# A change to a kernel

A Trainium2 kernel in raw Bass. Each change is traced through the code before it is run; then its result is given, and at the end why.

## The inputs

From the reference program:

~~~python
kernel_name = 'mk_dlrm_tower_d1_rec_r8_20a897'
~~~

The reference program's inputs, by name, type and shape:

~~~text
r_dense_features: float32 [512, 128]
ids: int32 [512, 26]
tbl_0: float32 [12500, 128]
tbl_1: float32 [1250, 128]
tbl_2: float32 [125000, 128]
tbl_3: float32 [12500, 128]
tbl_4: float32 [1250, 128]
tbl_5: float32 [1000, 128]
tbl_6: float32 [12500, 128]
tbl_7: float32 [1250, 128]
tbl_8: float32 [1250, 128]
tbl_9: float32 [12500, 128]
tbl_10: float32 [12500, 128]
tbl_11: float32 [1000, 128]
tbl_12: float32 [1000, 128]
tbl_13: float32 [1000, 128]
tbl_14: float32 [1250, 128]
tbl_15: float32 [12500, 128]
tbl_16: float32 [1250, 128]
tbl_17: float32 [12500, 128]
tbl_18: float32 [12500, 128]
tbl_19: float32 [1250, 128]
tbl_20: float32 [1000, 128]
tbl_21: float32 [1250, 128]
tbl_22: float32 [1250, 128]
tbl_23: float32 [1250, 128]
tbl_24: float32 [1000, 128]
tbl_25: float32 [1000, 128]
W_top1: float32 [607, 512]
b_top1: float32 [512]
W_top2: float32 [512, 256]
b_top2: float32 [256]
W_top3: float32 [256, 1]
~~~

## The kernel

This version passes the check below.

~~~python
import concourse.bass as bass
from concourse import mybir
from contextlib import ExitStack
P = 128
F = 26
NF = F + 1
SLOT = 32
T = 4
SH = NF // 2
ROWS = NF + SH
ZF = 9
ZT = NF // ZF
ZP = ZF * SH
QB = 4
TABLE_ROWS = [12500, 1250, 125000, 12500, 1250, 1000, 12500, 1250, 1250, 12500, 12500, 1000, 1000, 1000,
              1250, 12500, 1250, 12500, 12500, 1250, 1000, 1250, 1250, 1250, 1000, 1000]
NP = 8
PICKED = sorted(range(F), key=lambda f: TABLE_ROWS[f])[:NP]
GATHERED = [f for f in range(F) if f not in PICKED]
NGA = len(GATHERED)
SLOTS = GATHERED + [F] + PICKED
OP = 125
CH = [TABLE_ROWS[f] // OP for f in PICKED]
MAXCH = max(CH)
ACT_BLOCKS = 1
WARM = 20
BUF = 3
RING = 12
NG = -(-(NGA + 1) // QB)
H1, H2 = 512, 256
def dlrm_kernel(nc, x, ids, ids_picked, tables, w_pairs, w_dense, b1, w2, b2, w3, out):
    fp32, fp32r, i32 = mybir.dt.float32, mybir.dt.float32r, mybir.dt.int32
    ALU, ACT = mybir.AluOpType, mybir.ActivationFunctionType
    with ExitStack() as ctx:
        def sb(name, shape, dt=fp32):
            return ctx.enter_context(nc.sbuf_tensor(name, shape, dt))
        def ps(name, shape):
            return ctx.enter_context(nc.psum_tensor(name, shape, fp32))
        def sem(name):
            return ctx.enter_context(nc.semaphore(name))
        idx = sb("idx", [P, T, F], i32)
        rows = sb("rows", [P, 2, NGA, P])
        idp = sb("idp", [OP, BUF, T, P], i32)
        key = sb("key", [OP, len(set(CH)), MAXCH])
        keyi = sb("keyi", [OP, len(set(CH)), MAXCH], i32)
        raw = sb("raw", [OP, BUF, MAXCH, P])
        hi = sb("hi", [OP, 2, MAXCH, P], fp32r)
        lo = sb("lo", [OP, 2, MAXCH, P], fp32r)
        dist = sb("dist", [OP, T * P])
        hot = sb("hot", [OP, RING, T * P], fp32r)
        dense = sb("dense", [P, T, P])
        ET = sb("ET", [P, T, SLOT, P // SLOT, SLOT])
        xT = sb("xT", [P, T, P])
        S = sb("S", [P, 2, NF, SLOT])
        G = sb("G", [P, ROWS, SLOT])
        z = sb("z", [P, 2, NF, SH])
        zT = sb("zT", [P, 2, ZT, P])
        h1T = sb("h1T", [P, H1 // P, P])
        h2 = sb("h2", [P, H2])
        h2w = sb("h2w", [P, H2])
        y = sb("y", [P, T])
        wp = sb("wp", [P, ZT, H1])
        wd = sb("wd", [P, 2, H1])
        wds = sb("wds", [P, H1])
        w2s = sb("w2s", [P, H1 // P, H2])
        b2s = sb("b2s", [P, H2])
        w3s = sb("w3s", [P, H2])
        zero = sb("zero", [P, P])
        ident = sb("ident", [P, P])
        TP = [ps(f"TP{i}", [P, QB, P]) for i in range(2)]
        GP = [ps(f"GP{i}", [P, 2, 512]) for i in range(2)]
        PL = ps("PL", [P, H1])
        PM = ps("PM", [P, 512])
        s_ids, s_x, s_wp, s_wd, s_w2, s_bw = (sem(n) for n in ("s_ids", "s_x", "s_wp", "s_wd", "s_w2", "s_bw"))
        s_gath = [[sem(f"s_gath{t}_{n}") for n in range(NG)] for t in range(T)]
        s_zero = sem("s_zero")
        s_ident = sem("s_ident")
        s_fill = sem("s_fill")
        s_wds = sem("s_wds")
        s_tp = sem("s_tp")
        s_et = sem("s_et")
        s_key = sem("s_key")
        s_raw = [[sem(f"s_raw{b}"), sem(f"s_idp{b}")] for b in range(BUF)]
        s_hi = sem("s_hi")
        s_lo = sem("s_lo")
        s_hot = [sem("s_hot0"), sem("s_hot1")]
        s_dist = sem("s_dist")
        s_used = sem("s_used")
        s_pc = sem("s_pc")
        s_gram = sem("s_gram")
        s_sa = sem("s_sa")
        s_sv = sem("s_sv")
        s_g = sem("s_g")
        s_zp = sem("s_zp")
        s_z = sem("s_z")
        s_zc = sem("s_zc")
        s_l1 = sem("s_l1")
        s_h1 = sem("s_h1")
        s_l2 = sem("s_l2")
        s_h2 = sem("s_h2")
        s_y = sem("s_y")
        s_out = sem("s_out")
        block = ctx.enter_context(nc.Block())
        PB = [PL, PM]
        def slots(n):
            return range(QB * n, min(QB * n + QB, NGA + 1))
        def used(j):
            return sum(CH[:j])
        def builder(j, c):
            return 0 if c >= CH[j] - ACT_BLOCKS else 1
        def built(e, j, c):
            return sum(len([b for b in range(CH[i]) if builder(i, b) == e and (i < j or b <= c)]) for i in range(j + 1))
        def kind(j):
            return sorted(set(CH)).index(CH[j])
        def banks(t, m):
            first = NG * (t + 1)
            if not 0 <= t < T - 1:
                return range(0)
            ends = [first + 2, first + 4, first + NG, first + NG] if t == 0 else \
                [first + 1, first + 2, first + 3, first + NG]
            return range(max(ends[m - 1] if m else first, NP - 1), ends[m])
        def circular():
            return bass.AP(G[:, :, :].tensor, G[:, :, :].offset + SLOT,
                           [list(G[:, :, :].ap[0]), [SLOT + 1, NF], [SLOT, SH]])
        def load_table(queue, j):
            queue.dma_start(raw[:, j % BUF, 0:CH[j], :],
                            tables[PICKED[j]].rearrange("(p c) d -> p c d", p=OP)).then_inc(s_raw[j % BUF][0], 16)
        def load_ids(queue, j):
            queue.dma_start(idp[:, j % BUF, :, :].rearrange("k t p -> k (t p)"),
                            ids_picked[j:j + 1, :, :].rearrange("a t p -> a (t p)").to_broadcast([OP, T * P])
                            ).then_inc(s_raw[j % BUF][1], 16)
        @block.sync
        def _(sp):
            sp.dma_start(idx[:, :, :], ids.rearrange("(p t) f -> p t f", t=T)).then_inc(s_ids, 16)
            def load_picked(j):
                if j >= BUF:
                    sp.wait_ge(s_lo, j - BUF + 1)
                if j >= 1:
                    load_table(sp, j)
                if j >= BUF:
                    for e in range(2):
                        sp.wait_ge(s_hot[e], built(e, j - BUF, CH[j - BUF] - 1))
                load_ids(sp, j)
            for j in range(BUF):
                load_picked(j)
            sp.dma_start(dense[:, :, :], x.rearrange("(p t) d -> p t d", t=T)).then_inc(s_x, 16)
            sp.dma_start(wd[:, :, :], w_dense.rearrange("a k n -> k a n")).then_inc(s_wd, 16)
            sp.dma_start(wp[0:ZP, :, :], w_pairs.rearrange("i k n -> k i n")).then_inc(s_wp, 16)
            sp.dma_start(wp[ZP:ZP + 1, ZT - 1, :], b1.rearrange("(a n) -> a n", a=1)).then_inc(s_wp, 16)
            sp.dma_start(w2s[:, :, :], w2.rearrange("(c k) n -> k c n", k=P)).then_inc(s_w2, 16)
            sp.dma_start(b2s[:, :], b2.rearrange("(a n) -> a n", a=1).to_broadcast([P, H2])).then_inc(s_bw, 16)
            sp.dma_start(w3s[:, :], w3.rearrange("n a -> a n").to_broadcast([P, H2])).then_inc(s_bw, 16)
            for j in range(BUF, NP):
                load_picked(j)
            sp.wait_ge(s_y, T)
            sp.dma_start(out.rearrange("(p t) a -> p (t a)", t=T), y[:, :]).then_inc(s_out, 16)
            sp.wait_ge(s_out, 16)
        @block.gpsimd
        def _(pool):
            nc.gpsimd.memset(zero[:, :], 0.0).then_inc(s_zero, 1)
            pool.wait_ge(s_zero, 1)
            nc.gpsimd.affine_select(out=ident[:, :], in_=zero[:, :], compare_op=ALU.not_equal, fill=1.0,
                                    base=0, pattern=[[-1, P]], channel_multiplier=1).then_inc(s_ident, 1)
            for k, ch in enumerate(sorted(set(CH))):
                nc.gpsimd.iota(keyi[:, k, :], pattern=[[1, MAXCH]], base=0, channel_multiplier=ch).then_inc(s_key, 1)
            pool.wait_ge(s_ids, 16)
            for t in range(T):
                for k, f in enumerate(GATHERED):
                    if t >= 2 and k % QB == 0:
                        pool.wait_ge(s_tp, NG * (t - 2) + k // QB + 1)
                    pool.indirect_dma_start(
                        out=rows[:, t % 2, k, :], out_offset=None, in_=tables[f],
                        in_offset=bass.IndirectOffsetOnAxis(ap=idx[:, t, f:f + 1], axis=0),
                    ).then_inc(s_gath[t][k // QB], 16)
        def copy_features(eng, copy, i):
            t, n = i // NG, i % NG
            eng.wait_ge(s_tp, i + 1)
            fs = slots(n)
            if fs[-1] == NGA:
                copy(xT[:, t, :], TP[i % 2][:, len(fs) - 1, :])
            copy(ET[:, t, :, :, fs[0]:fs[-1] + 1].rearrange("d r q f -> d f q r"),
                 TP[i % 2][:, 0:len(fs), :].rearrange("d f (q r) -> d f q r", r=SLOT)).then_inc(s_et, 1)
        def copy_products(eng, copy, done, t, m, quadrants):
            if t >= 2 and m == 0:
                eng.wait_ge(s_g, 2 * (t - 1))
            k = 4 * t + m
            eng.wait_ge(s_gram, k + 1)
            for j in quadrants:
                q = slice(SLOT * j, SLOT * (j + 1))
                src = GP[k % 2][q, :, 0:16 * NF].rearrange("p b (r c) -> p b r c", r=4)[:, :, :, NF * j:NF * (j + 1)]
                dst = S[q, t % 2, :, 8 * m:8 * m + 8].rearrange("p g (b r) -> p b r g", b=2)
                last = copy(dst, src)
            last.then_inc(done, 1)
        @block.scalar
        def _(act):
            def copy(dst, src):
                return nc.scalar.activation(dst, src, ACT.Copy)
            def pairs(t):
                act.wait_ge(s_z, t + 1)
                if t == 0:
                    act.wait_ge(s_fill, 1)
                if t >= 2:
                    act.wait_ge(s_l1, t - 1)
                copy(zT[0:ZP, t % 2, :, :], PM[0:ZP, 0:ZT * P].rearrange("k (i p) -> k i p", i=ZT)).then_inc(s_zc, 1)
            def relu1(t):
                act.wait_ge(s_l1, t + 1)
                if t >= 1:
                    act.wait_ge(s_l2, t)
                nc.scalar.activation(h1T[:, :, :].rearrange("k c p -> k (c p)"), PL[:, :], ACT.Relu).then_inc(s_h1, 1)
            def split_hi(j):
                act.wait_ge(s_raw[j % BUF][0], 16 * (j // BUF + 1))
                if j >= 2:
                    act.wait_ge(s_used, used(j - 1))
                copy(hi[:, j % 2, 0:CH[j], :], raw[:, j % BUF, 0:CH[j], :]).then_inc(s_hi, 1)
            def picked(j):
                act.wait_ge(s_used, used(j + 1))
                copy(ET[:, :, :, :, NGA + 1 + j].rearrange("d t r q -> d t q r"),
                     PB[j % 2][:, :].rearrange("d (t q r) -> d t q r", t=T, r=SLOT)).then_inc(s_pc, 1)
            def one_hot(j):
                act.wait_ge(s_raw[j % BUF][1], 16 * (j // BUF + 1))
                if j == 0:
                    act.wait_ge(s_key, len(set(CH)) + 1)
                for c in range(CH[j]):
                    q = used(j) + c
                    if builder(j, c) != 0:
                        continue
                    b = built(0, j, c)
                    if b > 1:
                        act.wait_ge(s_hot[0], b - 1)
                    nc.scalar.activation(dist[:, :], idp[:, j % BUF, :, :].rearrange("k t p -> k (t p)"), ACT.Abs,
                                         bias=key[:, kind(j), c:c + 1], scale=-1.0).then_inc(s_dist, 1)
                    act.wait_ge(s_dist, b)
                    if q >= RING:
                        act.wait_ge(s_used, q - RING + 1)
                    nc.scalar.activation(hot[:, q % RING, :], dist[:, :], ACT.Relu,
                                         bias=1.0, scale=-1.0).then_inc(s_hot[0], 1)
            load_table(act, 0)
            split_hi(0)
            one_hot(0)
            for j in range(NP):
                if j + 1 < NP:
                    split_hi(j + 1)
                    one_hot(j + 1)
                if j == 0:
                    nc.scalar.memzero(ET[:, :, :, :, NF:SLOT]).then_inc(s_fill, 1)
                picked(j)
                if j >= 1:
                    copy_features(act, copy, j - 1)
            for t in range(T):
                for m in range(4):
                    copy_products(act, copy, s_sa, t, m, (0, 1))
                    if t >= 1 and m == 1:
                        pairs(t - 1)
                    if t >= 1 and m == (3 if t == T - 1 else 2):
                        relu1(t - 1)
                    for i in banks(t, m):
                        copy_features(act, copy, i)
            pairs(T - 1)
            relu1(T - 1)
        @block.vector
        def _(dve):
            def copy(dst, src):
                return nc.vector.tensor_copy(dst, src)
            def swap(t):
                dve.wait_ge(s_sa, 4 * (t + 1))
                dve.wait_ge(s_sv, 4 * (t + 1))
                if t >= 1:
                    dve.wait_ge(s_zp, t)
                nc.vector.transpose(G[:, 0:NF, :], S[:, t % 2, :, :]).then_inc(s_g, 1)
                nc.vector.transpose(G[:, NF:ROWS, :], S[:, t % 2, 0:SH, :]).then_inc(s_g, 1)
                dve.wait_ge(s_g, 2 * (t + 1))
                if t >= 2:
                    dve.wait_ge(s_z, t - 1)
                copy(z[:, t % 2, :, :], circular()).then_inc(s_zp, 1)
            def score(t):
                dve.wait_ge(s_l2, t + 1)
                if t == 0:
                    dve.wait_ge(s_bw, 32)
                if t >= 1:
                    dve.wait_ge(s_y, t)
                nc.vector.tensor_tensor(h2[:, :], PM[:, 0:H2], b2s[:, :], ALU.add).then_inc(s_h2, 1)
                dve.wait_ge(s_h2, t + 1)
                nc.vector.scalar_tensor_tensor(out=h2w[:, :], in0=h2[:, :], scalar=0.0, in1=w3s[:, :],
                                               op0=ALU.max, op1=ALU.mult,
                                               accum_out=y[:, t:t + 1]).then_inc(s_y, 1)
            def split_lo(j):
                dve.wait_ge(s_hi, j + 1)
                if j >= 2:
                    dve.wait_ge(s_used, used(j - 1))
                nc.vector.tensor_tensor(lo[:, j % 2, 0:CH[j], :], raw[:, j % BUF, 0:CH[j], :],
                                        hi[:, j % 2, 0:CH[j], :].bitcast(fp32), ALU.subtract).then_inc(s_lo, 1)
            def one_hot(j):
                dve.wait_ge(s_raw[j % BUF][1], 16 * (j // BUF + 1))
                for c in range(CH[j]):
                    q = used(j) + c
                    if builder(j, c) != 1:
                        continue
                    if q >= RING:
                        dve.wait_ge(s_used, q - RING + 1)
                    nc.vector.tensor_scalar(hot[:, q % RING, :], idp[:, j % BUF, :, :].rearrange("k t p -> k (t p)"),
                                            key[:, kind(j), c:c + 1], None, ALU.is_equal).then_inc(s_hot[1], 1)
            nc.vector.memset(zT[:, :, :, :], 1.0).then_inc(s_fill, 1)
            dve.wait_ge(s_key, len(set(CH)))
            copy(key[:, :, :], keyi[:, :, :]).then_inc(s_key, 1)
            dve.wait_ge(s_key, len(set(CH)) + 1)
            for j in range(NP):
                one_hot(j)
                split_lo(j)
            dve.wait_ge(s_wd, 16)
            nc.vector.tensor_tensor(wds[:, :], wd[:, 0, :], wd[:, 1, :], ALU.add).then_inc(s_wds, 1)
            for t in range(T + 1):
                if t < T:
                    for m in range(4):
                        copy_products(dve, copy, s_sv, t, m, (2, 3))
                    swap(t)
                if t >= 1:
                    score(t - 1)
        @block.tensor
        def _(pe):
            def look_up(j):
                if j >= 2:
                    pe.wait_ge(s_pc, j - 1)
                for c in range(CH[j]):
                    if c == 0:
                        pe.wait_ge(s_hi, j + 1)
                    pe.wait_ge(s_hot[builder(j, c)], built(builder(j, c), j, c))
                    nc.tensor.matmul(PB[j % 2][:, :], hi[:, j % 2, c, :], hot[:, (used(j) + c) % RING, :],
                                     start=c == 0, stop=False)
                for c in range(CH[j]):
                    if c == 0:
                        pe.wait_ge(s_lo, j + 1)
                    nc.tensor.matmul(PB[j % 2][:, :], lo[:, j % 2, c, :], hot[:, (used(j) + c) % RING, :],
                                     start=False, stop=c == CH[j] - 1).then_inc(s_used, 1)
            def transposes(i):
                t, n = i // NG, i % NG
                fs = slots(n)
                pe.wait_ge(s_gath[t][n], 16 * len([f for f in fs if f < NGA]))
                if i >= 2:
                    pe.wait_ge(s_et, i - 1)
                if i == NG - 1:
                    pe.wait_ge(s_x, 16)
                for k, f in enumerate(fs):
                    src = rows[:, t % 2, f, :] if f < NGA else dense[:, t, :]
                    last = nc.tensor.transpose(TP[i % 2][:, k, :], src, ident[:, :])
                last.then_inc(s_tp, 1)
            def products(t, m):
                if m == 0:
                    pe.wait_ge(s_et, NG * (t + 1))
                    if t == 0:
                        pe.wait_ge(s_pc, NP)
                        pe.wait_ge(s_fill, 2)
                k = 4 * t + m
                if k >= 2:
                    pe.wait_ge(s_sa, k - 1)
                    pe.wait_ge(s_sv, k - 1)
                for r in range(8 * m, 8 * m + 8):
                    four = ET[:, t, r, :, :]
                    c = 4 * NF * (r % 4)
                    last = nc.tensor.matmul(GP[k % 2][:, (r // 4) % 2, c:c + 4 * NF], four, four[:, :, 0:NF],
                                            start=True, stop=True)
                last.then_inc(s_gram, 1)
            def pair_transposes(t):
                pe.wait_ge(s_zp, t + 1)
                if t >= 1:
                    pe.wait_ge(s_h2, min(t, T - 2))
                for i in range(ZT):
                    last = nc.tensor.transpose(PM[0:ZP, P * i:P * (i + 1)], z[:, t % 2, ZF * i:ZF * (i + 1), :], ident[:, :])
                last.then_inc(s_z, 1)
            def layer1(t):
                if t == 0:
                    pe.wait_ge(s_wds, 1)
                    pe.wait_ge(s_wp, 32)
                if t >= 1:
                    pe.wait_ge(s_h1, t)
                pe.wait_ge(s_zc, t + 1)
                for n in range(0, H1, P):
                    nc.tensor.matmul(PL[:, n:n + P], wds[:, n:n + P], xT[:, t, :], start=True, stop=False)
                    for i in range(ZT):
                        k = ZP + (i == ZT - 1)
                        last = nc.tensor.matmul(PL[:, n:n + P], wp[0:k, i, n:n + P], zT[0:k, t % 2, i, :],
                                                start=False, stop=i == ZT - 1)
                last.then_inc(s_l1, 1)
            def layer2(t):
                if t == 0:
                    pe.wait_ge(s_w2, 16)
                pe.wait_ge(s_zc, t + 2 if t == T - 2 else t + 1)
                if t == T - 1:
                    pe.wait_ge(s_h2, t)
                pe.wait_ge(s_h1, t + 1)
                for c in range(H1 // P):
                    last = nc.tensor.matmul(PM[:, 0:H2], h1T[:, c, :], w2s[:, c, :],
                                            start=c == 0, stop=c == H1 // P - 1)
                last.then_inc(s_l2, 1)
            pe.wait_ge(s_ident, 1)
            for k in range(WARM):
                nc.tensor.transpose(PL[:, 0:P], ident[:, :], ident[:, :])
            for j in range(NP):
                look_up(j)
                if j >= 1:
                    transposes(j - 1)
            for t in range(T):
                for m in range(4):
                    products(t, m)
                    if t >= 1 and m == 1:
                        pair_transposes(t - 1)
                    if t >= 1 and m == (3 if t == T - 1 else 2):
                        layer1(t - 1)
                    for i in banks(t, m):
                        transposes(i)
                if 1 <= t < T - 1:
                    layer2(t - 1)
            pair_transposes(T - 1)
            layer2(T - 2)
            layer1(T - 1)
            layer2(T - 1)
def pair_rows():
    order = []
    for i in range(NF):
        for s in range(1, SH + 1):
            a, b = sorted((SLOTS[i], SLOTS[(i + s) % NF]))
            if b == F:
                order.append(P + a)
            else:
                order.append(P + F + a * F - a * (a + 1) // 2 + b - a - 1)
    return order
def kernel(**inputs):
    import numpy as np
    import concourse.bacc as bacc
    from concourse import mybir as mb
    from concourse.bass_utils import run_bass_kernel_spmd
    w1 = np.asarray(inputs["W_top1"])
    arrays = {name: np.ascontiguousarray(a) for name, a in inputs.items() if name != "W_top1"}
    arrays["w_pairs"] = np.ascontiguousarray(w1[pair_rows()].reshape(ZT, ZP, H1))
    arrays["w_dense"] = np.ascontiguousarray(np.stack([w1[0:P], w1[-P:]]))
    arrays["ids_picked"] = np.ascontiguousarray(arrays["ids"].reshape(P, T, F)[:, :, PICKED].transpose(2, 1, 0))
    nc = bacc.Bacc("TRN2", target_bir_lowering=False, num_devices=1)
    ap = {name: nc.dram_tensor("in_" + name, a.shape, mb.dt.from_np(a.dtype), kind="ExternalInput").ap()
          for name, a in arrays.items()}
    batch = arrays["ids"].shape[0]
    out = nc.dram_tensor("out_0", (batch, 1), mb.dt.float32, kind="ExternalOutput").ap()
    dlrm_kernel(nc, ap["r_dense_features"], ap["ids"], ap["ids_picked"], [ap[f"tbl_{f}"] for f in range(F)],
                ap["w_pairs"], ap["w_dense"], ap["b_top1"], ap["W_top2"], ap["b_top2"], ap["W_top3"], out)
    r = run_bass_kernel_spmd(nc, [{"in_" + name: a for name, a in arrays.items()}], core_ids=[0])
    return r.results[0]["out_0"]
~~~

## The check

Each version is built for the chip and then run in the instruction-level simulator with its race detector on. The run must end, and the outputs must be finite and agree with the reference within bounds. A version can fail by a data race, a semaphore race, a deadlock, NaN or inf, wrong values, a read of memory that it has not written, or a refusal by the build. The simulator fills memory that was never written with NaN and refuses most reads of bytes that still belong to an earlier tile.

## Change 1, to the kernel above

~~~diff
--- before.py
+++ after.py
@@ -5,6 +5,7 @@
 F = 26
 NF = F + 1
 SLOT = 32
+NC = NF + 1
 T = 4
 SH = NF // 2
 ROWS = NF + SH
@@ -23,6 +24,7 @@
 CH = [TABLE_ROWS[f] // OP for f in PICKED]
 MAXCH = max(CH)
 ACT_BLOCKS = 1
+SPLIT = (2, 3)
 WARM = 20
 BUF = 3
 RING = 12
@@ -49,10 +51,15 @@
         dist = sb("dist", [OP, T * P])
         hot = sb("hot", [OP, RING, T * P], fp32r)
         dense = sb("dense", [P, T, P])
-        ET = sb("ET", [P, T, SLOT, P // SLOT, SLOT])
+        ET = [None] * T
+        for t in range(2):
+            with nc.sbuf_tensor(f"ET{t}", [P, SLOT, P // SLOT, SLOT], fp32) as ET[t]:
+                pass
+            ET[t + 2] = sb(f"ET{t + 2}", [P, SLOT, 2, P // SLOT, SLOT], fp32r)
+        later = sb("later", [P, T - 2, SLOT, P // SLOT, NP])
         xT = sb("xT", [P, T, P])
         S = sb("S", [P, 2, NF, SLOT])
-        G = sb("G", [P, ROWS, SLOT])
+        G = sb("G", [P, ROWS, ROWS])
         z = sb("z", [P, 2, NF, SH])
         zT = sb("zT", [P, 2, ZT, P])
         h1T = sb("h1T", [P, H1 // P, P])
@@ -87,7 +94,11 @@
         s_dist = sem("s_dist")
         s_used = sem("s_used")
         s_pc = sem("s_pc")
+        s_el = sem("s_el")
+        s_ph = sem("s_ph")
+        s_pl = sem("s_pl")
         s_gram = sem("s_gram")
+        s_wrap = sem("s_wrap")
         s_sa = sem("s_sa")
         s_sv = sem("s_sv")
         s_g = sem("s_g")
@@ -119,9 +130,18 @@
             ends = [first + 2, first + 4, first + NG, first + NG] if t == 0 else \
                 [first + 1, first + 2, first + 3, first + NG]
             return range(max(ends[m - 1] if m else first, NP - 1), ends[m])
-        def circular():
-            return bass.AP(G[:, :, :].tensor, G[:, :, :].offset + SLOT,
-                           [list(G[:, :, :].ap[0]), [SLOT + 1, NF], [SLOT, SH]])
+        def circular(step):
+            return bass.AP(G[:, :, :].tensor, G[:, :, :].offset + step,
+                           [list(G[:, :, :].ap[0]), [ROWS + 1, NF], [step, SH]])
+        def steps(t):
+            return 8 if t in SPLIT else 4
+        def steps_to(t):
+            return sum(steps(i) for i in range(t))
+        def quarter(t, m):
+            n = steps(t) // 4
+            return range(n * m, n * m + n)
+        def low_banks(i):
+            return len([b for b in range(i) if b // NG in SPLIT])
         def load_table(queue, j):
             queue.dma_start(raw[:, j % BUF, 0:CH[j], :],
                             tables[PICKED[j]].rearrange("(p c) d -> p c d", p=OP)).then_inc(s_raw[j % BUF][0], 16)
@@ -178,12 +198,14 @@
             fs = slots(n)
             if fs[-1] == NGA:
                 copy(xT[:, t, :], TP[i % 2][:, len(fs) - 1, :])
-            copy(ET[:, t, :, :, fs[0]:fs[-1] + 1].rearrange("d r q f -> d f q r"),
+            if t >= 2 and n == 0:
+                eng.wait_ge(s_gram, steps_to(t - 1))
+            copy(features(t, fs[0], fs[-1] + 1).rearrange("d r q f -> d f q r"),
                  TP[i % 2][:, 0:len(fs), :].rearrange("d f (q r) -> d f q r", r=SLOT)).then_inc(s_et, 1)
         def copy_products(eng, copy, done, t, m, quadrants):
             if t >= 2 and m == 0:
                 eng.wait_ge(s_g, 2 * (t - 1))
-            k = 4 * t + m
+            k = steps_to(t) + m
             eng.wait_ge(s_gram, k + 1)
             for j in quadrants:
                 q = slice(SLOT * j, SLOT * (j + 1))
@@ -191,10 +213,29 @@
                 dst = S[q, t % 2, :, 8 * m:8 * m + 8].rearrange("p g (b r) -> p b r g", b=2)
                 last = copy(dst, src)
             last.then_inc(done, 1)
+        def features(t, slot, to, part=0):
+            return ET[t][:, :, part, :, slot:to] if t in SPLIT else ET[t][:, :, :, slot:to]
+        def no_features(n):
+            return bass.AP(zero[:, :].tensor, zero[:, :].offset,
+                           [list(zero[:, :].ap[0]), [P // SLOT, SLOT], [1, P // SLOT], [0, n]])
+        def diagonal(t, m, part):
+            for j in range(4):
+                q = slice(SLOT * j, SLOT * (j + 1))
+                src = GP[(steps_to(t) + m) % 2][q, :, 0:16 * NC].rearrange("p b (r c) -> p b r c", r=2)
+                c = NC * (4 * part + j)
+                yield (src[:, :, :, c:c + NF],
+                       S[q, t % 2, :, 4 * m:4 * m + 4].rearrange("p g (b r) -> p b r g", b=2))
         @block.scalar
         def _(act):
             def copy(dst, src):
                 return nc.scalar.activation(dst, src, ACT.Copy)
+            def halve_products(t, m):
+                if m == 0:
+                    act.wait_ge(s_g, 2 * (t - 1))
+                act.wait_ge(s_gram, steps_to(t) + m + 1)
+                for src, dst in diagonal(t, m, 0):
+                    last = nc.scalar.activation(dst, src, ACT.Copy, scale=0.5)
+                last.then_inc(s_sa, 1)
             def pairs(t):
                 act.wait_ge(s_z, t + 1)
                 if t == 0:
@@ -214,8 +255,18 @@
                 copy(hi[:, j % 2, 0:CH[j], :], raw[:, j % BUF, 0:CH[j], :]).then_inc(s_hi, 1)
             def picked(j):
                 act.wait_ge(s_used, used(j + 1))
-                copy(ET[:, :, :, :, NGA + 1 + j].rearrange("d t r q -> d t q r"),
-                     PB[j % 2][:, :].rearrange("d (t q r) -> d t q r", t=T, r=SLOT)).then_inc(s_pc, 1)
+                src = PB[j % 2][:, :].rearrange("d (t q r) -> d t q r", t=T, r=SLOT)
+                for t in range(2):
+                    copy(ET[t][:, :, :, NGA + 1 + j].rearrange("d r q -> d q r"), src[:, t]).then_inc(s_pc, 1)
+                copy(later[:, :, :, :, j].rearrange("d t r q -> d t q r"), src[:, 2:T]).then_inc(s_pc, 1)
+            def late_rows(t):
+                act.wait_ge(s_gram, steps_to(t - 1))
+                if t == 2:
+                    act.wait_ge(s_pc, 3 * NP)
+                    act.wait_ge(s_zero, 1)
+                copy(features(t, NF, SLOT), no_features(SLOT - NF)).then_inc(s_ph, 1)
+                copy(features(t, NF, NC, 1), no_features(NC - NF)).then_inc(s_ph, 1)
+                copy(features(t, NGA + 1, NF), later[:, t - 2, :, :, :]).then_inc(s_ph, 1)
             def one_hot(j):
                 act.wait_ge(s_raw[j % BUF][1], 16 * (j // BUF + 1))
                 if j == 0:
@@ -242,13 +293,20 @@
                     split_hi(j + 1)
                     one_hot(j + 1)
                 if j == 0:
-                    nc.scalar.memzero(ET[:, :, :, :, NF:SLOT]).then_inc(s_fill, 1)
+                    for t in range(2):
+                        nc.scalar.memzero(features(t, NF, SLOT)).then_inc(s_fill, 1)
                 picked(j)
                 if j >= 1:
                     copy_features(act, copy, j - 1)
             for t in range(T):
                 for m in range(4):
-                    copy_products(act, copy, s_sa, t, m, (0, 1))
+                    for k in quarter(t, m):
+                        if t in SPLIT:
+                            halve_products(t, k)
+                        else:
+                            copy_products(act, copy, s_sa, t, k, (0, 1))
+                    if m == 0 and 2 <= t + 1 < T:
+                        late_rows(t + 1)
                     if t >= 1 and m == 1:
                         pairs(t - 1)
                     if t >= 1 and m == (3 if t == T - 1 else 2):
@@ -262,16 +320,41 @@
             def copy(dst, src):
                 return nc.vector.tensor_copy(dst, src)
             def swap(t):
-                dve.wait_ge(s_sa, 4 * (t + 1))
-                dve.wait_ge(s_sv, 4 * (t + 1))
+                dve.wait_ge(s_sa, steps_to(t + 1))
+                dve.wait_ge(s_sv, steps_to(t + 1))
                 if t >= 1:
                     dve.wait_ge(s_zp, t)
-                nc.vector.transpose(G[:, 0:NF, :], S[:, t % 2, :, :]).then_inc(s_g, 1)
-                nc.vector.transpose(G[:, NF:ROWS, :], S[:, t % 2, 0:SH, :]).then_inc(s_g, 1)
+                nc.vector.transpose(G[:, 0:NF, 0:SLOT], S[:, t % 2, :, :]).then_inc(s_g, 1)
+                nc.vector.transpose(G[:, NF:ROWS, 0:SLOT], S[:, t % 2, 0:SH, :]).then_inc(s_g, 1)
                 dve.wait_ge(s_g, 2 * (t + 1))
                 if t >= 2:
                     dve.wait_ge(s_z, t - 1)
-                copy(z[:, t % 2, :, :], circular()).then_inc(s_zp, 1)
+                if t in SPLIT:
+                    copy(G[:, 0:NF, NF:ROWS], G[:, 0:NF, 0:SH]).then_inc(s_wrap, 1)
+                    dve.wait_ge(s_wrap, len([i for i in SPLIT if i <= t]))
+                    nc.vector.tensor_tensor(z[:, t % 2, :, :], circular(ROWS), circular(1), ALU.add).then_inc(s_zp, 1)
+                else:
+                    copy(z[:, t % 2, :, :], circular(ROWS)).then_inc(s_zp, 1)
+            def add_products(t, m):
+                k = steps_to(t) + m
+                dve.wait_ge(s_sa, k + 1)
+                for src, dst in diagonal(t, m, 1):
+                    last = nc.vector.tensor_tensor(dst, src, dst, ALU.add)
+                last.then_inc(s_sv, 1)
+            def low_features(i):
+                t, n = i // NG, i % NG
+                fs = slots(n)
+                dve.wait_ge(s_et, i + 1)
+                if n == 0:
+                    dve.wait_ge(s_gram, steps_to(t - 1))
+                upper, lower = (features(t, fs[0], fs[-1] + 1, part).rearrange("d r q f -> d f q r") for part in (0, 1))
+                nc.vector.tensor_tensor(lower, TP[i % 2][:, 0:len(fs), :].rearrange("d f (q r) -> d f q r", r=SLOT),
+                                        upper.bitcast(fp32), ALU.subtract).then_inc(s_el, 1)
+            def low_late_rows(t):
+                dve.wait_ge(s_ph, 3 * (t - 1))
+                dve.wait_ge(s_gram, steps_to(t - 1))
+                nc.vector.tensor_tensor(features(t, NGA + 1, NF, 1), later[:, t - 2, :, :, :],
+                                        features(t, NGA + 1, NF).bitcast(fp32), ALU.subtract).then_inc(s_pl, 1)
             def score(t):
                 dve.wait_ge(s_l2, t + 1)
                 if t == 0:
@@ -311,15 +394,28 @@
             for t in range(T + 1):
                 if t < T:
                     for m in range(4):
-                        copy_products(dve, copy, s_sv, t, m, (2, 3))
-                    swap(t)
+                        for k in quarter(t, m):
+                            if t in SPLIT:
+                                add_products(t, k)
+                            else:
+                                copy_products(dve, copy, s_sv, t, k, (2, 3))
+                        if m == 3:
+                            swap(t)
+                        elif t + 1 in SPLIT:
+                            if m == 0:
+                                low_late_rows(t + 1)
+                            for i in banks(t, m):
+                                low_features(i)
                 if t >= 1:
                     score(t - 1)
+                if t + 1 in SPLIT:
+                    for i in banks(t, 3):
+                        low_features(i)
         @block.tensor
         def _(pe):
             def look_up(j):
                 if j >= 2:
-                    pe.wait_ge(s_pc, j - 1)
+                    pe.wait_ge(s_pc, 3 * (j - 1))
                 for c in range(CH[j]):
                     if c == 0:
                         pe.wait_ge(s_hi, j + 1)
@@ -337,6 +433,8 @@
                 pe.wait_ge(s_gath[t][n], 16 * len([f for f in fs if f < NGA]))
                 if i >= 2:
                     pe.wait_ge(s_et, i - 1)
+                    if (i - 2) // NG in SPLIT:
+                        pe.wait_ge(s_el, low_banks(i - 1))
                 if i == NG - 1:
                     pe.wait_ge(s_x, 16)
                 for k, f in enumerate(fs):
@@ -347,17 +445,29 @@
                 if m == 0:
                     pe.wait_ge(s_et, NG * (t + 1))
                     if t == 0:
-                        pe.wait_ge(s_pc, NP)
-                        pe.wait_ge(s_fill, 2)
-                k = 4 * t + m
+                        pe.wait_ge(s_pc, 3 * NP)
+                        pe.wait_ge(s_fill, 3)
+                    if t >= 2:
+                        pe.wait_ge(s_ph, 3 * (t - 1))
+                    if t in SPLIT:
+                        pe.wait_ge(s_el, low_banks(NG * (t + 1)))
+                        pe.wait_ge(s_pl, len([i for i in SPLIT if i <= t]))
+                k = steps_to(t) + m
                 if k >= 2:
                     pe.wait_ge(s_sa, k - 1)
                     pe.wait_ge(s_sv, k - 1)
-                for r in range(8 * m, 8 * m + 8):
-                    four = ET[:, t, r, :, :]
-                    c = 4 * NF * (r % 4)
-                    last = nc.tensor.matmul(GP[k % 2][:, (r // 4) % 2, c:c + 4 * NF], four, four[:, :, 0:NF],
-                                            start=True, stop=True)
+                if t in SPLIT:
+                    for r in range(4 * m, 4 * m + 4):
+                        four = ET[t][:, r, :, :, :]
+                        c = 8 * NC * (r % 2)
+                        last = nc.tensor.matmul(GP[k % 2][:, (r // 2) % 2, c:c + 8 * NC], four[:, 0],
+                                                four[:, :, :, 0:NC], start=True, stop=True)
+                else:
+                    for r in range(8 * m, 8 * m + 8):
+                        four = ET[t][:, r, :, :]
+                        c = 4 * NF * (r % 4)
+                        last = nc.tensor.matmul(GP[k % 2][:, (r // 4) % 2, c:c + 4 * NF], four, four[:, :, 0:NF],
+                                                start=True, stop=True)
                 last.then_inc(s_gram, 1)
             def pair_transposes(t):
                 pe.wait_ge(s_zp, t + 1)
@@ -400,15 +510,16 @@
                     transposes(j - 1)
             for t in range(T):
                 for m in range(4):
-                    products(t, m)
+                    for k in quarter(t, m):
+                        products(t, k)
                     if t >= 1 and m == 1:
                         pair_transposes(t - 1)
                     if t >= 1 and m == (3 if t == T - 1 else 2):
                         layer1(t - 1)
+                    if 1 <= t < T - 1 and m == 3:
+                        layer2(t - 1)
                     for i in banks(t, m):
                         transposes(i)
-                if 1 <= t < T - 1:
-                    layer2(t - 1)
             pair_transposes(T - 1)
             layer2(T - 2)
             layer1(T - 1)
~~~

### Trace

1. The diff in order.
- `NC = 28` and `SPLIT = (2, 3)` are new constants.
- `ET` becomes four tensors. ET0 and ET1 are opened and closed at once; ET2 and ET3 (fp32r, two parts) are allocated right after each. `later` is new, and `G` becomes [P,40,40].
- Semaphores `s_el`, `s_ph`, `s_pl` and `s_wrap` are new.
- `circular(step)`, `steps`, `quarter`, `low_banks`, `features`, `no_features` and `diagonal` are new or changed helpers.
- ACT gains `halve_products` and `late_rows`; `picked` has three increments and the memzero two.
- DVE gains the wrap, `add_products`, `low_features` and `low_late_rows`.
- PE gains waits, a split product, and an earlier `layer2`.

2. Constants: NGA=18, NG=5, NF=27, SH=13, ROWS=40, CH=[8×7, 10], MAXCH=10. Steps per t are 4, 4, 8, 8, so `steps_to` is 0, 4, 8, 16, 24. `banks` gives t=0: 7,8 at m=1 and 9 at m=2; t=1: 10, 11, 12, then 13,14; t=2: 15, 16, 17, then 18,19.

3. Does SBUF still fit? Bytes per partition: idx 416, rows 18432, idp 6144, key and keyi 160, raw 15360, hi and lo 20480, dist 2048, hot 24576, dense 2048, ET2 and ET3 65536, later 8192, xT 2048, S 6912, G 6400, z 2808, zT 3072, h1T 2048, h2 and h2w 2048, y 16, wp 6144, wd and wds 6144, w2s 4096, b2s and w3s 2048, zero and ident 1024. The sum is 208200. The Trainium skill's SBUF page leaves about 208 KiB, so about 4,600 bytes remain. PSUM is unchanged at eight banks.

4. Where do ET0 and ET1 lie? Each is closed before the next `sb`, so with space given back ET2 starts at ET0's address and ET3 at ET1's. ET0 is the first 16 KiB of ET2's 32 KiB; ET1 is allocated after ET2. The four reduce to two aliased pairs.

5. Can ET2 be overwritten while PE still reads ET0? Writers are `late_rows(2)` (`s_gram >= steps_to(1)` = 4, all products of t=0), `copy_features(10)` (the same wait at n=0; later banks follow on ACT), and on DVE `low_late_rows(2)` and `low_features(10)`, each with that wait. For ET3 the value is 8, all products of t=1. ET0's writers are ACT copies and memzeros, which the PE waited for through `s_pc >= 24`, `s_fill >= 3` and `s_et`. The pair is ordered in both directions.

6. Is every byte of ET2 that is read also written? The stationary `four[:, 0]` reads upper slots 0–31: 0–18 from `copy_features`, 19–26 from `later`, 27–31 from `no_features(5)`. The moving operand reads both parts, slots 0–27. Lower 0–18 come from `low_features`, 19–26 from `low_late_rows`, 27 from `no_features(1)`. `no_features` indexes 4·31+3=127 in `zero`, behind `s_zero`. PE waits `s_ph` 3 then 6, `s_el` 5 then 10, `s_pl` 1 then 2, which are exactly the totals.

7. Operands. The moving AP is 2·4·28 = 224 columns at offset 0 or 224, ending at 448 inside a bank. Samples r=4m..4m+3 go to banks 0,0,1,1, which `diagonal` reverses as (b r) with r=2 and column 28·(4·part+j). Both operands are fp32r, written as fp32r by ACT or DVE in the manner of `hi` and `lo`. `add_products` and `low_features` have one PSUM input each, and every AP has at most three free dims.

8. Is the arithmetic right? S holds 0.5·hi·hi + hi·lo. `circular(40)` addresses 40+41i+40s = G[i+s+1, i], largest index 1586 < 1600. `circular(1)` addresses G[i, i+1+s], with column up to 39; columns 27–39 are the wrap of 0–12. Their sum is hi·hi + hi·lo + lo·hi; only lo·lo is dropped. Rows 27–39 of G come from the second transpose.

9. G's ordering: the wrap runs after `s_g >= 2(t+1)`, the add after `s_wrap` 1 or 2, and the next transposes after `s_zp >= t`. The 32-wide transposes now write rows of pitch 40; each 32-element run remains whole, and the VectorE page's 32×32 blocks are kept.

10. PSUM banks. ACT reads all quadrants of GP[k%2] in `halve_products`, and DVE reads them only after `s_sa >= k+1`. PE rewrites at k after `s_sa` and `s_sv` reach k-1. TP: DVE reads after `s_et >= i+1`, so not beside ACT; PE reuses at i after `s_et >= i-1` and, from i=12, `s_el >= low_banks(i-1)`, where i=12 needs 1 (bank 10) and i=19 needs 8 (bank 17). No two engines meet in a bank × quadrant.

11. S reuse: `halve_products(2,0)` waits `s_g >= 2`, t=3 waits 4; DVE's add comes behind `s_sa`. `swap` waits 4, 8, 16, 24 on both counters.

12. Can the new waits form a cycle? At t=1, PE issues products(1,3), layer2(0), then transposes 13 and 14, needing `s_el` 2 and 3. DVE supplies those from low 11 (m=1) and low 12 (m=2), before swap(1). DVE's score(0) needs `s_l2 >= 1`, from a layer2(0) that PE now issues ahead of those transposes; then low 13 and 14 run, giving `s_el` 5 for products(2,0). layer2(0) needs `s_h1 >= 1`, from relu1(0) at ACT's m=2.

13. At t=2, products(2,2) has k=10 and needs 9, from add(2,0). pair_transposes(1) needs `s_h2 >= 1`, from score(0). transposes(17) need 6, from low 15 at m=0. late_rows(3) needs `s_gram >= 8`, already met. score(1) precedes low 18 and 19, and layer2(1) precedes transposes 18 and 19. At t=3 no banks remain; the tail keeps pair_transposes(3), `s_zc >= 4`, layer2(2), as before. No cycle appears.

14. Changed counts: `look_up(j)` waits 3(j-1), the end of picked(j-2). `s_fill` sums to 3 (two memzeros, one memset). ACT's `s_fill >= 1` could be met by its own memzero, yet the memset is ordered through PE's wait for 3 before any `s_z`.

15. Weighing: no fault was found. The riskiest new access is the write of ET2 and ET3 over ET0 and ET1, closed by `wait_ge(s_gram, steps_to(t - 1))` on ACT and on DVE. Residual doubts are the roughly 4.6 KB of space and the strided transpose output. The forecast is a pass.

Verdict before the run: it passes the check (chance of passing: 83 in 100).

### Result

The version passed the check.

## Why change 1 passed

A near version was refused by the build:

~~~text
AssertionError: scalar_tensor_tensor: in0 and in1 cannot both be in PSUM; an instruction reads at most one non-scalar input from PSUM (copy one to SBUF first)
  line 539, in kernel: dlrm_kernel(nc, ap["r_dense_features"], ap["ids"], ap["ids_picked"], [ap[f"tbl_{f}"] for f in range(F)],
  line 295, in dlrm_kernel: @block.vector
  line 386, in _: merge(t, k)
  line 325, in merge: last = nc.vector.scalar_tensor_tensor(
~~~

From that version to this one (the hunks that bear on the fault; 8 others are left out):

~~~diff
--- before.py
+++ after.py
@@ -136,7 +141,4 @@
             n = steps(t) // 4
             return range(n * m, n * m + n)
-        def by_act(k):
-            whole = [i for t in range(T) for i in range(steps_to(t), steps_to(t + 1)) if t not in SPLIT]
-            return len([i for i in whole if i < k])
         def low_banks(i):
             return len([b for b in range(i) if b // NG in SPLIT])
@@ -215,8 +214,27 @@
                 last = copy(dst, src)
             last.then_inc(done, 1)
+        def features(t, slot, to, part=0):
+            return ET[t][:, :, part, :, slot:to] if t in SPLIT else ET[t][:, :, :, slot:to]
+        def no_features(n):
+            return bass.AP(zero[:, :].tensor, zero[:, :].offset,
+                           [list(zero[:, :].ap[0]), [P // SLOT, SLOT], [1, P // SLOT], [0, n]])
+        def diagonal(t, m, part):
+            for j in range(4):
+                q = slice(SLOT * j, SLOT * (j + 1))
+                src = GP[(steps_to(t) + m) % 2][q, :, 0:16 * NC].rearrange("p b (r c) -> p b r c", r=2)
+                c = NC * (4 * part + j)
+                yield (src[:, :, :, c:c + NF],
+                       S[q, t % 2, :, 4 * m:4 * m + 4].rearrange("p g (b r) -> p b r g", b=2))
         @block.scalar
         def _(act):
             def copy(dst, src):
                 return nc.scalar.activation(dst, src, ACT.Copy)
+            def halve_products(t, m):
+                if m == 0:
+                    act.wait_ge(s_g, 2 * (t - 1))
+                act.wait_ge(s_gram, steps_to(t) + m + 1)
+                for src, dst in diagonal(t, m, 0):
+                    last = nc.scalar.activation(dst, src, ACT.Copy, scale=0.5)
+                last.then_inc(s_sa, 1)
             def pairs(t):
                 act.wait_ge(s_z, t + 1)
@@ -281,6 +301,9 @@
             for t in range(T):
                 for m in range(4):
-                    if t not in SPLIT:
-                        copy_products(act, copy, s_sa, t, m, (0, 1))
+                    for k in quarter(t, m):
+                        if t in SPLIT:
+                            halve_products(t, k)
+                        else:
+                            copy_products(act, copy, s_sa, t, k, (0, 1))
                     if m == 0 and 2 <= t + 1 < T:
                         late_rows(t + 1)
@@ -298,6 +321,5 @@
                 return nc.vector.tensor_copy(dst, src)
             def swap(t):
-                if t not in SPLIT:
-                    dve.wait_ge(s_sa, by_act(steps_to(t + 1)))
+                dve.wait_ge(s_sa, steps_to(t + 1))
                 dve.wait_ge(s_sv, steps_to(t + 1))
                 if t >= 1:
@@ -314,16 +336,9 @@
                 else:
                     copy(z[:, t % 2, :, :], circular(ROWS)).then_inc(s_zp, 1)
-            def merge(t, m):
-                if m == 0:
-                    dve.wait_ge(s_g, 2 * (t - 1))
+            def add_products(t, m):
                 k = steps_to(t) + m
-                dve.wait_ge(s_gram, k + 1)
-                for j in range(4):
-                    q = slice(SLOT * j, SLOT * (j + 1))
-                    src = GP[k % 2][q, :, 0:16 * NF].rearrange("p b (r c) -> p b r c", r=2)
-                    dst = S[q, t % 2, :, 4 * m:4 * m + 4].rearrange("p g (b r) -> p b r g", b=2)
-                    last = nc.vector.scalar_tensor_tensor(
-                        out=dst, in0=src[:, :, :, NF * j:NF * (j + 1)], scalar=0.5,
-                        in1=src[:, :, :, NF * (4 + j):NF * (5 + j)], op0=ALU.mult, op1=ALU.add)
+                dve.wait_ge(s_sa, k + 1)
+                for src, dst in diagonal(t, m, 1):
+                    last = nc.vector.tensor_tensor(dst, src, dst, ALU.add)
                 last.then_inc(s_sv, 1)
             def low_features(i):
@@ -384,5 +397,5 @@
                         for k in quarter(t, m):
                             if t in SPLIT:
-                                merge(t, k)
+                                add_products(t, k)
                             else:
                                 copy_products(dve, copy, s_sv, t, k, (2, 3))
@@ -442,15 +455,15 @@
                 k = steps_to(t) + m
                 if k >= 2:
-                    pe.wait_ge(s_sa, by_act(k - 1))
+                    pe.wait_ge(s_sa, k - 1)
                     pe.wait_ge(s_sv, k - 1)
                 if t in SPLIT:
                     for r in range(4 * m, 4 * m + 4):
-                        four = ET[:, t % 2, r, :, :, :].bitcast(fp32r)
-                        c = 8 * NF * (r % 2)
-                        last = nc.tensor.matmul(GP[k % 2][:, (r // 2) % 2, c:c + 8 * NF], four[:, 0],
-                                                four[:, :, :, 0:NF], start=True, stop=True)
+                        four = ET[t][:, r, :, :, :]
+                        c = 8 * NC * (r % 2)
+                        last = nc.tensor.matmul(GP[k % 2][:, (r // 2) % 2, c:c + 8 * NC], four[:, 0],
+                                                four[:, :, :, 0:NC], start=True, stop=True)
                 else:
                     for r in range(8 * m, 8 * m + 8):
-                        four = ET[:, t % 2, r, 0, :, :]
+                        four = ET[t][:, r, :, :]
                         c = 4 * NF * (r % 4)
                         last = nc.tensor.matmul(GP[k % 2][:, (r // 4) % 2, c:c + 4 * NF], four, four[:, :, 0:NF],
~~~

The near version summed the two halves of each product in one Vector instruction. In `merge`, `in0=src[:, :, :, NF * j:NF * (j + 1)]` and `in1=src[:, :, :, NF * (4 + j):NF * (5 + j)]` both view `GP[k % 2]`, which is PSUM. The message names this `scalar_tensor_tensor` and states the rule: at most one non-scalar input from PSUM. The Trainium skill's PSUM page gives the same rule, and adds that the chip reads a second PSUM input as zeros and reports no error.

The passing version splits the step. `halve_products` lets ACT write `0.5` times the first half into `S`. `add_products` then runs `nc.vector.tensor_tensor(dst, src, dst, ALU.add)`, whose only PSUM input is `src`; `dst` is in `S`, in SBUF.

The split adds a handoff. `dve.wait_ge(s_sa, k + 1)` holds the add until ACT has written `S` and left the bank, and PE's `pe.wait_ge(s_sa, k - 1)` and `pe.wait_ge(s_sv, k - 1)` keep both readers clear before it rewrites the bank. Without `by_act`, `s_sa` counts all 24 steps, which matches `swap`'s 4, 8, 16, 24.

The near version stopped in the build, so its other differences, the `ET` layout among them, were not run.

The trace in hindsight. The forecast was right. Step 7 decided it: "`add_products` and `low_features` have one PSUM input each", the property that the near version lacked; steps 10 and 11 close the ACT-to-DVE handoff that replaces it. Recounting gives 208200 bytes in step 3, a last index of 1586 in step 8, and waits of 1 and 8 for banks 12 and 19 in step 10. Step 4 supposed how closed tensors give back their space; the printed lines do not show the addresses. The pass settles, for the build and the simulator, both doubts of step 15: the space and the transpose output with rows of pitch 40.

To carry over. When a Vector instruction combines two results of one matmul, count its PSUM tensor inputs; if one is first moved to SBUF by another engine, check the wait between that write and the add, and that the bank is rewritten only after both readers.
